# A change to a kernel

A Trainium2 kernel in raw Bass. Each change is traced through the code before it is run; then its result is given, and at the end why.

## The inputs

From the reference program:

~~~python
kernel_name = 'mk_seq_preln_d2_jaxref_r8_1d0784'
~~~

The reference program's inputs, by name, type and shape:

~~~text
L0_attn_x: float32 [2, 1024, 128]
L0_attn_Wq: float32 [128, 128]
L0_attn_Wk: float32 [128, 128]
L0_attn_Wv: float32 [128, 128]
L0_attn_Wo: float32 [128, 128]
L0_attn_W_gamma: float32 [16]
L0_attn_b_gamma: float32 [16]
L0_attn_W_lambda: float32 [16]
L0_attn_b_lambda: float32 [16]
L0_ffn_router_w: float32 [16, 128]
L0_ffn_bias: float32 [16]
L0_ffn_gate_w: float32 [16, 128, 128]
L0_ffn_up_w: float32 [16, 128, 128]
L0_ffn_down_w: float32 [16, 128, 128]
L0_ffn_sh_gate_w: float32 [128, 256]
L0_ffn_sh_up_w: float32 [128, 256]
L0_ffn_sh_down_w: float32 [256, 128]
L1_attn_A: float32 [128, 128]
L1_attn_B: float32 [128, 128]
L1_attn_C: float32 [128, 128]
L1_attn_gamma: float32 [128]
L1_attn_beta: float32 [128]
L1_ffn_q_w: float32 [128, 128]
L1_ffn_q_b: float32 [128]
L1_ffn_k_w: float32 [128, 64]
L1_ffn_k_b: float32 [64]
L1_ffn_v_w: float32 [128, 64]
L1_ffn_v_b: float32 [64]
L1_ffn_o_w: float32 [128, 128]
L1_ffn_o_b: float32 [128]
L1_ffn_router_w: float32 [128, 8]
L1_ffn_router_b: float32 [8]
L1_ffn_w1: float32 [8, 128, 256]
L1_ffn_b1: float32 [8, 256]
L1_ffn_w2: float32 [8, 256, 128]
L1_ffn_b2: float32 [8, 128]
~~~

## The kernel

This version passes the check below. Parts that the changes do not touch are left out, as marked.

~~~python
from contextlib import ExitStack
import concourse.bass as bass
from concourse import mybir
F32 = mybir.dt.float32
I32 = mybir.dt.int32
F16 = mybir.dt.float16
BF16 = mybir.dt.bfloat16
ALU = mybir.AluOpType
ACT = mybir.ActivationFunctionType
AX = mybir.AxisListType.X
B, T, D = 2, 1024, 128
P = 128
NT = B * T // P
TB = T // P
CH = 512
# ... lines 16 to 18 left out
WR = 4
SEG = 256
SEGS = T // SEG
H3, KPH = 16, 4
LAT = H3 * KPH
E1, TOPK = 8, 2
HG = 4
NHG = H3 // HG
# ... lines 27 to 29 left out
FIRST = "first"
class Chain:
    def __init__(self, eng, sem, base=0):
        self.eng, self.sem, self.base, self.n = eng, sem, base, 0
# ... lines 34 to 65 left out
MOMENTS = 3 + RSQRT
# ... lines 67 to 69 left out
def layer_norm(nc, link, dst, src, stats, small, done, n=NT):
    for i in range(n):
        ins = nc.vector.bn_stats(stats[:, i, :], src[:, i, :])
    link(ins)
    ln_moments(nc, link, stats, small)
    for i in range(n):
        nc.vector.tensor_scalar(dst[:, i, :], src[:, i, :], small[:, 0, i:i + 1], small[:, 1, i:i + 1],
                                ALU.subtract, ALU.mult).then_inc(done, 1)
# ... lines 78 to 80 left out
def build(nc, a, out):
    ctx = ExitStack()
    with ctx:
        def sb(name, shape, dt=F32):
            return ctx.enter_context(nc.sbuf_tensor(name, shape, dt))
        def sem(name):
            return ctx.enter_context(nc.semaphore(name))
        banks = ctx.enter_context(nc.psum_tensor("banks", [P, 8, 512], F32))
        ps = [banks[:, i, :] for i in range(8)]
        m = {
# ... lines 91 to 96 stand in the diff
            gated_recurrence(nc, own, a, m, g, ps)
        with ExitStack() as both:
            m["wt"] = both.enter_context(nc.sbuf_tensor("wt", [P, WR, 3, D], F32))
            m["comb"] = both.enter_context(nc.sbuf_tensor("comb", [P, NT, E0], F32))
            with ExitStack() as own:
                grouped_experts(nc, own, a, m, ps)
            with ExitStack() as own:
# ... lines 104 to 106 left out
def scoped(nc, own):
    def sb(name, shape, dt=F32):
        return own.enter_context(nc.sbuf_tensor(name, shape, dt))
    def sem(name):
        return own.enter_context(nc.semaphore(name))
    return sb, sem
def gated_recurrence(nc, own, a, m, g, ps):
    sb, sem = scoped(nc, own)
    x, xn, xT, stats, small, ident = (m[k] for k in ("x", "xn", "xT", "stats", "small", "ident"))
# ... lines 116 to 132 left out
    dve, xn_done, xT_ps, xT_done = sem("a_dve"), sem("a_xn"), sem("a_xT_ps"), sem("a_xT")
# ... lines 134 to 139 left out
    def spread(gate):
        return gate.rearrange("p i (h o) -> p (i h) o", o=1).broadcast_to([P, NT * H1, DK])
    with nc.Block() as block:
        @block.sync
        def _(sp):
# ... lines 145 to 147 left out
            for k, name in enumerate(("W_gamma", "b_gamma", "W_lambda", "b_lambda")):
                src = a[name].rearrange("(o h) -> o h", o=1)
                sp.dma_start(par[:, k, :], src.broadcast_to([P, H1])).then_inc(ld_p, 16)
        @block.scalar
        def _(act):
# ... lines 153 to 155 left out
            wo = a["WoT"].rearrange("(h j) e -> h j e", j=DK)
# ... lines 157 to 313 left out
def turn_tiles(nc, eng, ps, src, ident, ready, turned, first=0):
# ... lines 315 to 318 left out
    sb, sem = scoped(nc, own)
    x, xn, xT, stats, small, ident = (m[k] for k in ("x", "xn", "xT", "stats", "small", "ident"))
# ... lines 321 to 323 left out
    bias = sb("b_bias", [P, E0])
# ... lines 325 to 332 left out
    ld_c, ld_s, ld_w = sem("b_ld_c"), sem("b_ld_s"), [sem(f"b_ld_w{j}") for j in range(WR)]
    dve, xn_done, xT_ps, xT_done = sem("b_dve"), sem("b_xn"), sem("b_xT_ps"), sem("b_xT")
# ... lines 335 to 479 left out
def ranks(nc, link, out, val, beats, n):
    beats = beats[:, :, 0:n * n].rearrange("p t (i j) -> p t i j", j=n)
    for j in range(n):
        for lo, hi, op in ((0, j + 1, ALU.is_gt), (j + 1, n, ALU.is_ge)):
            if lo == n:
                continue
            ins = nc.vector.tensor_tensor(beats[:, :, lo:hi, j], val[:, :, j:j + 1].broadcast_to([P, NT, hi - lo]),
# ... lines 487 to 489 left out
def gelu_recurrence(nc, own, a, m, ps):
    sb, sem = scoped(nc, own)
    x, xn, xT, stats, small, ident = (m[k] for k in ("x", "xn", "xT", "stats", "small", "ident"))
# ... lines 493 to 507 left out
    cc = sb("c_cc", [P, 4, E0])
# ... lines 509 to 531 left out
    def chunks(engine, begin, turn, end):
# ... lines 533 to 538 left out
        with engine.Fori(0, ROUNDS - 1) as r:
            turn(SEGS - 1, r, "finished")
        turn(SEGS - 1, ROUNDS - 1, None)
    with nc.Block() as block:
        @block.sync
        def _(sp):
            for k, name in enumerate(("AT", "BT", "CT")):
# ... lines 546 to 551 stand in the diff
                    for j in range(WR):
                        sp.wait_ge(down_ps, c * (4 * E0) + f * (4 * WR) + 4 * (j + 1))
                        sp.dma_start(wt[:, j].rearrange("p m c -> p (m c)"),
                                     w[j, bass.ds(f, 1)].rearrange("o r c -> r (o c)")).then_inc(ld_w[j], 16)
        @block.scalar
        def _(act):
            nc.scalar.preload_act_table(ACT.Gelu)
            def begin(c):
                act.wait_ge(nxT_ps, c + 1)
                nc.scalar.copy(nxT[:, :, 0:SEG], ps[0][:].rearrange("p (b t) -> p b t", b=B)).then_inc(nxT_done, 1)
            def turn(c, r, beside):
                steps = c * SEG + r * RING
                tiles = c * (4 * E0) + r * (4 * WR)
                for s in range(RING):
# ... lines 566 to 569 left out
                    nc.scalar.activation(h1[:, s, :], z, ACT.Gelu, scale=1.0 / ZSCALE).then_inc(h1_done, 1)
# ... lines 571 to 678 left out
        def _(ve):
# ... lines 680 to 726 left out
            def finished_step(s, r):
                before = r * (2 * (MOMENTS + 1))
                for k, (stats_at, norm_at) in enumerate(((F_STATS, F_NORM), (F_STATS2, F_NORM2))):
# ... lines 730 to 736 left out
                    if stats_at <= s < stats_at + 4:
                        ins = nc.vector.bn_stats(stats4[:, s - stats_at, :], src(s - stats_at))
                        if s == stats_at + 3:
                            ins.then_inc(fm, 1)
                    elif stats_at + 4 <= s < norm_at:
                        step = s - stats_at - 4
# ... lines 743 to 767 left out
            for i in range(4):
                ins = nc.vector.bn_stats(stats4[:, i, :], tiles[i])
# ... lines 770 to 772 left out
            for i in range(4):
                ins = nc.vector.tensor_scalar(yn[:, i, :], tiles[i], small4[:, 0, i:i + 1], small4[:, 1, i:i + 1],
# ... lines 775 to 781 left out
def attention_experts(nc, own, a, m, ps, out):
    sb, sem = scoped(nc, own)
    e = {
# ... lines 785 to 789 left out
        "rb": sb("e_rb", [P, E1]),
        "ld_c": sem("e_ld_c"), "ld_w": [sem("e_ld_w0"), sem("e_ld_w1")],
    }
    with ExitStack() as inner:
        attention(nc, inner, a, m, ps, e)
    gelu_experts(nc, own, a, m, ps, e, out)
PARTS = 3
# ... lines 797 to 810 stand in the diff
    for h in range(H3):
        for t, parts in enumerate(TERMS):
            for side in range(2):
# ... lines 814 to 889 stand in the diff
                c = CHUNKS[q]
                act.wait_ge(xT_ps, 4 * q + 4)
                nc.scalar.copy(xT[:, CH * c:CH * c + CH], ps[c][:]).then_inc(xT_done, 1)
            def q_and_k(q):
# ... lines 894 to 939 stand in the diff
            for c in range(NC):
                act.wait_ge(mla_ps, c + 1)
                nc.scalar.activation(mla[:, CH * c:CH * c + CH], ps[4 + c][:], ACT.Identity, bias=col[:, 1:2]).then_inc(fin, 1)
# ... lines 943 to 959 stand in the diff
                for k in range(PARTS):
                    nc.gpsimd.tensor_copy(part[:, k, at], qk[:, at]).then_inc(split_b, 1)
                    if k < PARTS - 1:
# ... lines 963 to 989 stand in the diff
                c = CHUNKS[q]
                for i in range(4 * c, 4 * c + 4):
                    if i in NORMED:
                        pe.wait_ge(xn_done, NORMED.index(i) + 1)
                    nc.tensor.transpose(ps[c][:, P * (i % 4):P * (i % 4) + P], xn[:, i, :], ident[:]).then_inc(xT_ps, 1)
            def q_and_k(q):
                c = CHUNKS[q]
                pe.wait_ge(xT_done, q + 1)
# ... lines 998 to 1004 stand in the diff
                turn(q)
                q_and_k(q)
            for i in range(NT):
# ... lines 1008 to 1143 stand in the diff
                pe.wait_ge(aoT_done, c + 1)
                nc.tensor.matmul(ps[4 + c][:], wo[:], aoT[:, CH * c:CH * c + CH], start=True, stop=True).then_inc(mla_ps, 1)
# ... lines 1146 to 1152 stand in the diff
            ln_moments(nc, link, stats[:, 0:len(NORMED)], small[:, :, 0:len(NORMED)])
            for q, i in enumerate(NORMED):
                nc.vector.tensor_scalar(xn[:, i, :], x[:, i, :], small[:, 0, q:q + 1], small[:, 1, q:q + 1],
                                        ALU.subtract, ALU.mult).then_inc(xn_done, 1)
            for c in range(NC // B):
                ve.wait_ge(qk_done, CHUNKS.index(c) + 1)
                at = slice(CH * c, CH * c + CH)
                for k in range(PARTS):
                    nc.vector.tensor_copy(part[:, k, at], qk[:, at]).then_inc(split, 1)
# ... lines 1162 to 1235 stand in the diff
    mla, wt, b1, b2, rw, rb = (e[k] for k in ("mla", "wt", "b1", "b2", "rw", "rb"))
    ld_c, ld_w = e["ld_c"], e["ld_w"]
    b1e = sb("e_b1e", [P, 2, 2])
    rank = sb("e_rank", [P, NT, E1 * E1])
    rk = sb("e_rk", [P, NT, E1])
    pr = sb("e_pr", [P, NT, E1])
    tot = sb("e_tot", [P, NT])
# ... lines 1243 to 1245 left out
    dve, logit, arg, ex_done, comb_done = (sem("e_" + n) for n in ("dve", "logit", "arg", "ex", "comb"))
    cT_ps, cT_done, b_ps, b_in, h_ps, act_done, y_ps, acc_done = (
        sem("e_" + n) for n in ("cT_ps", "cT", "b_ps", "b_in", "h", "act", "y", "acc"))
    with nc.Block() as block:
# ... lines 1250 to 1263 left out
        def _(act):
# ... lines 1265 to 1271 left out
            def expert(n, k, turned=None):
                nc.scalar.copy(b1e[:, k], b1[:, bass.ds(n * 2, 2)]).then_inc(b_cur, 1)
                act.wait_ge(b_cur, n + 1)
                for c in range(NC):
                    act.wait_ge(y_ps, n * NC + (c + 1))
                    for h in range(2):
                        act.wait_ge(h_ps, n * (2 * NC) + (2 * c + h + 1))
                        nc.scalar.activation(act_[:, c % 2, h, :], ps[2 * (c % 2) + h][:], ACT.Gelu,
                                             bias=b1e[:, k, h:h + 1]).then_inc(act_done, 1)
# ... lines 1281 to 1288 left out
        def _(pe):
            pe.wait_ge(ld_c, 64)
            for i in range(NT):
                mm = nc.tensor.matmul(ps[6][:, E1 * i:E1 * i + E1], mla[:, P * i:P * i + P], rw[:], start=True, stop=True)
# ... lines 1293 to 1344 left out
        def _(ve):
# ... lines 1346 to 1369 left out
            def expert(n, last=False):
                for c in range(NC):
                    ve.wait_ge(y_ps, n * NC + (c + 3))
                    for i in range(4 * c, 4 * c + 4):
                        ins = nc.vector.scalar_tensor_tensor(out=x[:, i, :], in0=ps[4 + c % 2][:, P * (i % 4):P * (i % 4) + P],
# ... lines 1375 to 1377 left out
                    if last:
# ... lines 1379 to 1381 left out
                        nc.vector.tensor_tensor(xs, xs, ps[6 + c % 2][:], ALU.add).then_inc(b_in, 1)
# ... lines 1383 to 1385 left out
def kernel(**inputs):
# ... lines 1387 to 1391 left out
    arrays = {
        "x": i["L0_attn_x"],
        "WqT": i["L0_attn_Wq"].T, "WkT": i["L0_attn_Wk"].T, "WvT": i["L0_attn_Wv"].T, "WoT": i["L0_attn_Wo"].T,
        "W_gamma": i["L0_attn_W_gamma"], "b_gamma": i["L0_attn_b_gamma"],
        "W_lambda": i["L0_attn_W_lambda"], "b_lambda": i["L0_attn_b_lambda"],
        "ident": np.eye(128, dtype=np.float32),
        "AT": i["L1_attn_A"].T, "BT": i["L1_attn_B"].T, "CT": i["L1_attn_C"].T,
        "gamma": i["L1_attn_gamma"], "beta": i["L1_attn_beta"],
        "wqk": np.concatenate([i["L1_ffn_q_w"].reshape(128, 16, 8)[:, :, :4].reshape(128, 64), i["L1_ffn_k_w"]], axis=1),
# ... lines 1401 to 1408 stand in the diff
        "router0": i["L0_ffn_router_w"].T, "bias0": i["L0_ffn_bias"],
        "moe0": np.concatenate([
            np.concatenate([i["L0_ffn_gate_w"], i["L0_ffn_sh_gate_w"].reshape(128, 2, 128).transpose(1, 0, 2)]),
            np.concatenate([i["L0_ffn_up_w"], i["L0_ffn_sh_up_w"].reshape(128, 2, 128).transpose(1, 0, 2)]),
            np.concatenate([i["L0_ffn_down_w"], i["L0_ffn_sh_down_w"].reshape(2, 128, 128)])], axis=2),
    }
    arrays = {k: np.ascontiguousarray(v) for k, v in arrays.items()}
# ... lines 1416 to 1422 left out
~~~

## The check

Each version is built for the chip and then run in the instruction-level simulator with its race detector on. The run must end, and the outputs must be finite and agree with the reference within bounds. A version can fail by a data race, a semaphore race, a deadlock, NaN or inf, wrong values, a read of memory that it has not written, or a refusal by the build. The simulator fills memory that was never written with NaN and refuses most reads of bytes that still belong to an earlier tile.

## Change 1, to the kernel above

~~~diff
--- before.py
+++ after.py
@@ -91,6 +91,11 @@
             "x": sb("x", [P, NT, D]), "xn": sb("xn", [P, NT, D]), "xT": sb("xT", [P, B * T]),
             "stats": sb("stats", [P, NT, 6]), "small": sb("small", [P, 4, NT]),
             "ident": sb("ident", [P, P]), "banks": banks,
+        }
+        m["att"] = {
+            "wqk": sb("d_wqk", [P, P]), "wv": sb("d_wv", [P, LAT]), "wo": sb("d_wo", [LAT, D]), "col": sb("d_col", [P, 3]),
+            "vb": sb("d_vb", [P, LAT]), "sel": sb("d_sel", [P, NHG, 2, PARTS, P], BF16), "idb": sb("d_idb", [P, P], BF16),
+            "ld_c": sem("d_ldc"),
         }
         g = {"ld_x": [sem(f"ld_x{i}") for i in range(NC)], "ld_id": sem("ld_id")}
         with ExitStack() as own:
@@ -546,6 +551,13 @@
                 sp.dma_start(wABC[:, k, :], a[name]).then_inc(ld_a, 16)
             for k, name in enumerate(("gamma", "beta")):
                 sp.dma_start(gb[:, k, :], a[name].rearrange("(o e) -> o e", o=1).broadcast_to([P, D])).then_inc(ld_a, 16)
+            att = m["att"]
+            for dst, name in (("wqk", "wqk"), ("wv", "wv1"), ("wo", "wo1"), ("idb", "identb")):
+                sp.dma_start(att[dst][:], a[name]).then_inc(att["ld_c"], 16)
+            for k, name in enumerate(("bqk", "ob1", "rows")):
+                sp.dma_start(att["col"][:, k:k + 1], a[name].rearrange("(p o) -> p o", o=1)).then_inc(att["ld_c"], 16)
+            sp.dma_start(att["vb"][:], a["vb1"].rearrange("(o e) -> o e", o=1).broadcast_to([P, LAT])).then_inc(att["ld_c"], 16)
+            sp.dma_start(att["sel"][:].rearrange("p g s k c -> p (g s k c)"), a["sel"]).then_inc(att["ld_c"], 16)
             w = a["moe0"][0:E0].rearrange("(f k) r c -> k f r c", k=WR)
             with nc.sync.Fori(0, SEGS - 1) as c:
                 with nc.sync.Fori(0, E0 // WR) as f:
@@ -797,14 +809,17 @@
 TERMS = ((0, 0), (0, 1), (1, 0), (1, 1), (0, 2), (2, 0))
 MAX_ROW = len(TERMS) * KPH
 GROUPS = B * NHG
-UNITS = HG * TB
-AHEAD = 8
-PIECES = 4
-PIECE = T // PIECES
+HALVES = 2 * GROUPS
+UNITS = 16
+ALL_UNITS = HALVES * UNITS
+LAG = 20
+PV_LAG = 3
+NE = 16
+EXP_BANKS = 3
 NM = 1 + 2 * PARTS
+ATT_LOADS = 16 * 9
 TURN_AT = 6
-MAX_AT = UNITS - 2
-READ = 2 * PIECES
+T_END = ALL_UNITS + LAG + TURN_AT
 def selections():
     import numpy as np
     sel = np.zeros((2, H3, KPH, NHG, 2, PARTS, HG, 32), np.float32)
@@ -814,76 +829,88 @@
                 for k in range(KPH):
                     sel[side, h, k, h // HG, side, parts[side], h % HG, t * KPH + k] = 1
     return sel.reshape(P, NHG * 2 * PARTS * P)
+SPREADS = [(n, side, h) for n in range(GROUPS) for side in (1, 0) for h in range(2)]
+def half_of(unit):
+    g, u = unit // UNITS, unit % UNITS
+    return g, g // 2, g % 2, u
+def pair_uses():
+    maxima, turns, n = {}, {}, 0
+    for t in range(T_END):
+        if t < ALL_UNITS:
+            maxima[t] = n
+            n += 1
+        g = (t - LAG - UNITS - TURN_AT) / UNITS
+        if g >= 0 and g == int(g):
+            turns[int(g)] = n
+            n += 1
+    turns[HALVES - 1] = n
+    return maxima, turns
+def slot_uses():
+    spreads, rows, exps, n = {}, {}, {}, 0
+    for i in range(4):
+        spreads[i] = n
+        n += 1
+    for t in range(ALL_UNITS + LAG):
+        i = spread_at(t)
+        if i:
+            spreads[i] = n
+            n += 1
+        unit = t - LAG
+        if unit >= 0:
+            for j in range(2):
+                exps[2 * unit + j] = n
+                n += 1
+        if unit >= -1 and (unit + 1) % UNITS == 0 and unit + 1 < ALL_UNITS:
+            rows[(unit + 1) // UNITS] = n
+            n += 1
+    return spreads, rows, exps
+def spread_at(t):
+    i = 4 + t if t < LAG else 4 + LAG + (t - LAG) // 2 if (t - LAG) % 2 == 0 else 0
+    return i if i < len(SPREADS) else 0
 def attention(nc, own, a, m, ps, e):
     sb, sem = scoped(nc, own)
     x, xn, xT, stats, small, ident = (m[k] for k in ("x", "xn", "xT", "stats", "small", "ident"))
     banks, mla = m["banks"], e["mla"]
+    wqk, wv, wo, col, vb, sel, idb = (m["att"][k] for k in ("wqk", "wv", "wo", "col", "vb", "sel", "idb"))
+    ld_c = m["att"]["ld_c"]
     NORMED = seg_tiles(SEGS - 1)
     CHUNKS = (0, 2, 1, 3)
     assert not [i for i in NORMED if i // 4 in CHUNKS[:2]]
-    wqk = sb("d_wqk", [P, P])
-    wv = sb("d_wv", [P, LAT])
-    wo = sb("d_wo", [LAT, D])
-    col = sb("d_col", [P, 3 + HG])
-    vb = sb("d_vb", [P, LAT])
-    sel = sb("d_sel", [P, NHG, 2, PARTS, P], BF16)
-    idb = sb("d_idb", [P, P], BF16)
     qk = sb("d_qk", [P, B * T])
     part = sb("d_part", [P, PARTS, B * T], BF16)
     vall = sb("d_vall", [P, GROUPS, TB, HG, KPH])
     vs = sb("d_vs", [P, 2, TB, HG, 32])
     rows = sb("d_rows", [P, 2, GROUPS, T], BF16)
-    km = sb("d_km", [P, 2, HG, T], BF16)
-    qh = sb("d_qh", [P, 2, HG, T], BF16)
-    qm = sb("d_qm", [P, 2, T], BF16)
-    mx = sb("d_mx", [P, 2, TB, HG])
-    mtop = sb("d_mtop", [P, TB, HG])
-    mrow = sb("d_mrow", [P, TB, HG, 32], BF16)
-    NE = 2 * HG
-    ex = sb("d_ex", [P, NE, T])
-    ot = sb("d_ot", [P, T])
-    rs = sb("d_rs", [P, TB, HG])
+    qm = sb("d_qm", [P, 2, CH], BF16)
+    mx = sb("d_mx", [P, 2, 2, 4, HG])
+    mtop = sb("d_mtop", [P, 4, HG])
+    mrow = sb("d_mrow", [P, 2, 4, HG, 32], BF16)
+    ex = sb("d_ex", [P, NE, CH])
+    ot = sb("d_ot", [P, 2, CH])
+    rs = sb("d_rs", [P, 4, HG])
     ao = sb("d_ao", [P, NT, LAT])
     aoT = xT[0:LAT]
-    ld_c, dve, xn_done, xT_ps, xT_done = (sem("d_" + n) for n in ("ldc", "dve", "xn", "xT_ps", "xT"))
+    dve, xn_done, xT_ps, xT_done = (sem("d_" + n) for n in ("dve", "xn", "xT_ps", "xT"))
     qk_ps, qk_done, split, v_ps, v_done, hs_in = (sem("d_" + n) for n in ("qk_ps", "qk", "split", "v_ps", "v", "hs"))
     split_b, rest_b = sem("d_split_b"), sem("d_rest_b")
-    r_ps, r_out, km_done, qh_done, vs_done = (sem("d_" + n) for n in ("r_ps", "r_out", "km", "qh", "vs"))
-    s_ps, s_max, qm_ps, qm_out = (sem("d_" + n) for n in ("s_ps", "smax", "qm_ps", "qm_out"))
-    e_ps, e_done, pv, ot_done, ot_ps, ao_done = (sem("d_" + n) for n in ("e_ps", "e", "pv", "ot", "ot_ps", "ao"))
-    aoT_ps, aoT_done, mla_ps, fin = (sem("d_" + n) for n in ("aoT_ps", "aoT", "mla_ps", "fin"))
-    ready, mdve, rs_done = sem("d_ready"), sem("d_mdve"), sem("d_rs")
-    aov = ao[:].rearrange("p (b s) (g c) -> p b g s c", b=B, g=NHG)
-    SPREADS = [(n, side, h) for n in range(GROUPS) for side in (1, 0) for h in range(2)]
-    def bank_of(i):
-        return ps[2 + i % 6]
-    def groups(engine, body):
-        body(0, 0, False, 2)
-        body(1, 1, FIRST, 2)
-        with engine.Fori(1, GROUPS // 2 - 1) as f:
-            for k in range(2):
-                body(f * 2 + k, k, True, 2)
-        body(GROUPS - 2, 0, True, 1)
-        body(GROUPS - 1, 1, True, 0)
+    vs_done, ready, mrow_done, rs_done = (sem("d_" + n) for n in ("vs", "ready", "mrow", "rs"))
+    pair_ps, pair_out, slot_ps, slot_out = (sem("d_" + n) for n in ("pair_ps", "pair_out", "slot_ps", "slot_out"))
+    pv, ot_done, aoT_ps, aoT_done, mla_ps, fin = (sem("d_" + n) for n in ("pv", "ot", "aoT_ps", "aoT", "mla_ps", "fin"))
+    MAXIMA, TURNS = pair_uses()
+    SPREAD, QROWS, EXPS = slot_uses()
+    def slot(n):
+        return ps[4 + n % EXP_BANKS]
+    def pair(n):
+        return 2 * (n % 2)
     with nc.Block() as block:
         @block.sync
         def _(sp):
-            sp.dma_start(wqk[:], a["wqk"]).then_inc(ld_c, 16)
-            sp.dma_start(wv[:], a["wv1"]).then_inc(ld_c, 16)
-            sp.dma_start(wo[:], a["wo1"]).then_inc(ld_c, 16)
-            sp.dma_start(col[:, 0:1], a["bqk"].rearrange("(p o) -> p o", o=1)).then_inc(ld_c, 16)
-            sp.dma_start(col[:, 1:2], a["ob1"].rearrange("(p o) -> p o", o=1)).then_inc(ld_c, 16)
-            sp.dma_start(col[:, 2:3 + HG], a["rows"]).then_inc(ld_c, 16)
-            sp.dma_start(vb[:], a["vb1"].rearrange("(o e) -> o e", o=1).broadcast_to([P, LAT])).then_inc(ld_c, 16)
-            sp.dma_start(sel[:].rearrange("p g s k c -> p (g s k c)"), a["sel"]).then_inc(ld_c, 16)
-            sp.dma_start(idb[:], a["identb"]).then_inc(ld_c, 16)
             w = a["moe1"].rearrange("(f k) r c -> k f r c", k=2)
             for k in range(2):
                 sp.dma_start(e["wt"][:, k].rearrange("p m c -> p (m c)"), w[k, 0]).then_inc(e["ld_w"][k], 16)
             for dst, src in ((e["rw"][:], a["router1"]), (e["b1"][:], a["b1T"]), (e["b2"][:], a["b2"]),
                              (e["rb"][:], a["rb1"].rearrange("(o e) -> o e", o=1).broadcast_to([P, E1]))):
                 sp.dma_start(dst, src).then_inc(e["ld_c"], 16)
-        LOADS = 16 * 9
         @block.scalar
         def _(act):
             def turned(q):
@@ -894,46 +921,50 @@
                 c = CHUNKS[q]
                 act.wait_ge(qk_ps, q + 1)
                 nc.scalar.activation(qk[:, CH * c:CH * c + CH], ps[4 + c][:], ACT.Identity, bias=col[:, 0:1]).then_inc(qk_done, 1)
+            act.wait_ge(ld_c, ATT_LOADS)
             turned(0)
             turned(1)
-            act.wait_ge(ld_c, LOADS)
             q_and_k(0)
             q_and_k(1)
             for q in (2, 3):
                 turned(q)
                 q_and_k(q)
             nc.scalar.preload_act_table(ACT.Exp)
-            for i, (n, side, h) in enumerate(SPREADS):
-                act.wait_ge(r_ps, i + 1)
+            def spread(i):
+                n, side, h = SPREADS[i]
+                act.wait_ge(slot_ps, SPREAD[i] + 1)
                 dst = rows[:, side, n, CH * h:CH * h + CH]
                 if side:
-                    nc.scalar.activation(dst, bank_of(i)[:], ACT.Identity, bias=col[:, 2:3]).then_inc(r_out, 1)
+                    nc.scalar.activation(dst, slot(SPREAD[i])[:], ACT.Identity, bias=col[:, 2:3]).then_inc(slot_out, 1)
                 else:
-                    nc.scalar.copy(dst, bank_of(i)[:]).then_inc(r_out, 1)
-            def q_rows(n, k, h):
-                act.wait_ge(qm_ps, n * 2 + (h + 1))
-                nc.scalar.copy(qm[:, k, CH * h:CH * h + CH], ps[h][:]).then_inc(qm_out, 1)
-            def take_outputs(n, h):
-                act.wait_ge(pv, n * (TB * PIECES) + (READ + (TB - 1) * PIECES + 2 * (h + 1)))
-                nc.scalar.copy(ot[:, CH * h:CH * h + CH], ps[6 + h][:]).then_inc(ot_done, 1)
-            def group(n, k, before, after):
-                for u in range(UNITS):
-                    if after and u >= MAX_AT:
-                        q_rows(n + 1, 1 - k, u - MAX_AT)
-                    act.wait_ge(e_ps, n * UNITS + (u + 1))
-                    if u % HG == 0:
-                        act.wait_ge(pv, n * (TB * PIECES) + ((u // HG - 2) * PIECES + PIECES + READ))
-                    nc.scalar.activation(ex[:, u % NE, :], banks[:, 2 + 2 * (u % 2):4 + 2 * (u % 2), :].rearrange("p k c -> p (k c)"),
-                                         ACT.Exp, scale=0.5).then_inc(e_done, 1)
-                    if before and u in (2, 3):
-                        if before is not FIRST:
-                            act.wait_ge(ot_ps, n * 2 + (u - 5))
-                        take_outputs(n - 1, u - 2)
-            for h in range(2):
-                q_rows(0, 0, h)
-            groups(nc.scalar, group)
-            for h in range(2):
-                take_outputs(GROUPS - 1, h)
+                    nc.scalar.copy(dst, slot(SPREAD[i])[:]).then_inc(slot_out, 1)
+            def q_rows(g):
+                act.wait_ge(slot_ps, QROWS[g] + 1)
+                nc.scalar.copy(qm[:, g % 2, :], slot(QROWS[g])[:]).then_inc(slot_out, 1)
+            def exponent(op):
+                act.wait_ge(slot_ps, EXPS[op] + 1)
+                if op % HG == 0 and op >= NE:
+                    act.wait_ge(pv, op // HG - NE // HG + 1)
+                nc.scalar.activation(ex[:, op % NE, :], slot(EXPS[op])[:], ACT.Exp, scale=0.5).then_inc(slot_out, 1)
+            def take_outputs(g):
+                act.wait_ge(pv, TB * g + TB)
+                if g >= 2:
+                    act.wait_ge(pair_ps, TURNS[g - 2] + 1)
+                nc.scalar.copy(ot[:, g % 2, :], ps[7][:]).then_inc(ot_done, 1)
+            for i in range(4):
+                spread(i)
+            for t in range(ALL_UNITS + LAG):
+                if spread_at(t):
+                    spread(spread_at(t))
+                unit = t - LAG
+                if unit >= 0:
+                    exponent(2 * unit)
+                    exponent(2 * unit + 1)
+                    if unit % UNITS == PV_LAG and unit >= UNITS:
+                        take_outputs(unit // UNITS - 1)
+                if unit >= -1 and (unit + 1) % UNITS == 0 and unit + 1 < ALL_UNITS:
+                    q_rows((unit + 1) // UNITS)
+            take_outputs(HALVES - 1)
             for c in range(NC):
                 act.wait_ge(aoT_ps, 4 * c + 4)
                 nc.scalar.copy(aoT[:, CH * c:CH * c + CH], ps[c][0:LAT, :]).then_inc(aoT_done, 1)
@@ -943,17 +974,7 @@
         @block.gpsimd
         def _(pool):
             nc.gpsimd.memset(vs[:], 1.0).then_inc(vs_done, 1)
-            nc.gpsimd.memset(mrow[:].rearrange("p s h c -> p (s h c)"), 0.0).then_inc(ready, 1)
-            pool.wait_ge(xn_done, len(NORMED))
-            lastv = lambda t: t[:].rearrange("p (b c q) d -> p c b q d", b=B, q=SEG // P)[:, SEGS - 1]
-            nc.gpsimd.tensor_tensor(lastv(x), lastv(x), lastv(xn), ALU.add).then_inc(hs_in, 1)
-            def one_head_rows(dst, side, n, done):
-                for hh in range(HG):
-                    src = rows[:, side, bass.ds(n, 1), :].rearrange("p o t -> p (o t)")
-                    nc.gpsimd.tensor_tensor(dst[:, hh, :], src, col[:, 3 + hh:4 + hh].broadcast_to([P, T]), ALU.mult).then_inc(done, 1)
-            def values_of(n, k):
-                src = vall[:, bass.ds(n, 1)].rearrange("p o s h k -> p (o s) h k")
-                nc.gpsimd.tensor_copy(vs[:, k, :, :, 0:KPH], src).then_inc(vs_done, 1)
+            nc.gpsimd.memset(mrow[:].rearrange("p k s h c -> p (k s h c)"), 0.0).then_inc(ready, 1)
             for c in range(NC // B, NC):
                 pool.wait_ge(qk_done, CHUNKS.index(c) + 1)
                 at = slice(CH * c, CH * c + CH)
@@ -963,27 +984,34 @@
                         pool.wait_ge(split_b, PARTS * (c - NC // B) + k + 1)
                         nc.gpsimd.tensor_tensor(qk[:, at], qk[:, at], part[:, k, at], ALU.subtract).then_inc(rest_b, 1)
                         pool.wait_ge(rest_b, (PARTS - 1) * (c - NC // B) + k + 1)
-            pool.wait_ge(ld_c, LOADS)
-            pool.wait_ge(r_out, 4)
-            one_head_rows(km[:, 0], 1, 0, km_done)
-            pool.wait_ge(r_out, 8)
-            one_head_rows(qh[:, 1], 0, 1, qh_done)
+            pool.wait_ge(xn_done, len(NORMED))
+            lastv = lambda t: t[:].rearrange("p (b c q) d -> p c b q d", b=B, q=SEG // P)[:, SEGS - 1]
+            nc.gpsimd.tensor_tensor(lastv(x), lastv(x), lastv(xn), ALU.add).then_inc(hs_in, 1)
+            def values_of(n):
+                if n >= 2:
+                    pool.wait_ge(pv, 2 * TB * (n - 1))
+                nc.gpsimd.tensor_copy(vs[:, n % 2, :, :, 0:KPH], vall[:, n]).then_inc(vs_done, 1)
+            def maxima_to_rows(g):
+                part_of = lambda p: mrow[:, g % 2, :, :, MAX_ROW + p]
+                pool.wait_ge(pair_out, MAXIMA[UNITS * g + UNITS - 1] + 1)
+                if g >= 2:
+                    pool.wait_ge(slot_ps, QROWS[g - 2] + 1)
+                nc.gpsimd.tensor_tensor(mtop[:], mx[:, g % 2, 0], mx[:, g % 2, 1], ALU.max).then_inc(mrow_done, 1)
+                pool.wait_ge(mrow_done, NM * g + 1)
+                nc.gpsimd.tensor_scalar(mtop[:], mtop[:], -1.0, None, ALU.mult).then_inc(mrow_done, 1)
+                for p in range(PARTS):
+                    pool.wait_ge(mrow_done, NM * g + 2 * p + 2)
+                    nc.gpsimd.tensor_copy(part_of(p), mtop[:]).then_inc(mrow_done, 1)
+                    if p < PARTS - 1:
+                        pool.wait_ge(mrow_done, NM * g + 2 * p + 3)
+                        nc.gpsimd.tensor_tensor(mtop[:], mtop[:], part_of(p), ALU.subtract).then_inc(mrow_done, 1)
             pool.wait_ge(v_done, B)
             pool.wait_ge(vs_done, 1)
-            values_of(0, 0)
-            def group(n, k, more):
-                if more:
-                    pool.wait_ge(s_ps, n * (2 * UNITS) + 2 * UNITS)
-                    one_head_rows(qh[:, k], 0, n + 2, qh_done)
-                pool.wait_ge(e_ps, n * UNITS + 1)
-                one_head_rows(km[:, 1 - k], 1, n + 1, km_done)
-                pool.wait_ge(pv, n * (TB * PIECES) + (READ + 1))
-                values_of(n + 1, 1 - k)
-            pool.wait_ge(r_out, len(SPREADS))
-            with nc.gpsimd.Fori(0, GROUPS // 2 - 1) as f:
-                for k in range(2):
-                    group(f * 2 + k, k, True)
-            group(GROUPS - 2, 0, False)
+            pool.wait_ge(ready, 1)
+            for g in range(HALVES):
+                if g % 2 == 0:
+                    values_of(g // 2)
+                maxima_to_rows(g)
         @block.tensor
         def _(pe):
             def turn(q):
@@ -998,7 +1026,7 @@
                 nc.tensor.matmul(ps[4 + c][:], wqk[:], xT[:, CH * c:CH * c + CH], start=True, stop=True).then_inc(qk_ps, 1)
             turn(0)
             turn(1)
-            pe.wait_ge(ld_c, LOADS)
+            pe.wait_ge(ld_c, ATT_LOADS)
             q_and_k(0)
             q_and_k(1)
             for q in (2, 3):
@@ -1008,136 +1036,102 @@
                 nc.tensor.matmul(ps[i // 8][:, LAT * (i % 8):LAT * (i % 8) + LAT], xT[:, P * i:P * i + P], wv[:],
                                  start=True, stop=True).then_inc(v_ps, 1)
             pe.wait_ge(qk_done, NC)
+            def take_slot(n):
+                if n >= EXP_BANKS:
+                    pe.wait_ge(slot_out, n - EXP_BANKS + 1)
+            def take_pair(n):
+                if n >= 2:
+                    pe.wait_ge(pair_out, n - 1)
             def spread(i):
                 n, side, h = SPREADS[i]
                 c = (n // NHG) * T + CH * h
-                if i >= 6:
-                    pe.wait_ge(r_out, i - 5)
+                take_slot(SPREAD[i])
                 if SPREADS[i - 1][0] == NHG - 1 and n == NHG:
                     pe.wait_ge(split_b, PARTS * NC // B)
                 for k in range(PARTS):
                     if i < 4:
                         pe.wait_ge(split, PARTS * (c // CH) + k + 1)
-                    mm = nc.tensor.matmul(bank_of(i)[:], sel[:, n % NHG, side, k, :], part[:, k, c:c + CH],
+                    mm = nc.tensor.matmul(slot(SPREAD[i])[:], sel[:, n % NHG, side, k, :], part[:, k, c:c + CH],
                                           start=(k == 0), stop=(k == PARTS - 1))
-                mm.then_inc(r_ps, 1)
-            def scores(n, k, u, h, seen=None):
-                if seen is None and n is not FIRST:
-                    seen = n * (2 * UNITS) + (2 * u + h - 1)
-                if seen is not None:
-                    pe.wait_ge(s_max, seen)
-                nc.tensor.matmul(ps[h][:], qh[:, k, u % HG, P * (u // HG):P * (u // HG) + P],
-                                 rows[:, 1, bass.ds(0 if n is FIRST else n, 1), CH * h:CH * h + CH].rearrange("p o t -> p (o t)"),
-                                 start=True, stop=True).then_inc(s_ps, 1)
-            def scores_beside(n, k, u, after, h, seen=None):
-                if u + AHEAD < UNITS:
-                    if after >= 1:
-                        scores(n + 1, 1 - k, u + AHEAD, h, seen)
-                elif after >= 2:
-                    if u + AHEAD == UNITS and h == 0:
-                        pe.wait_ge(qh_done, n * HG + 3 * HG)
-                    scores(n + 2, k, u + AHEAD - UNITS, h, seen)
-            def q_and_max(n, h, seen):
-                pe.wait_ge(mdve, n * NM + NM)
-                pe.wait_ge(s_max, seen)
-                nc.tensor.matmul(ps[h][:], idb[:], rows[:, 0, bass.ds(n, 1), CH * h:CH * h + CH].rearrange("p o t -> p (o t)"),
+                mm.then_inc(slot_ps, 1)
+            def scores(unit):
+                g, n, qh, u = half_of(unit)
+                tile, heads, kh = u // 4, u // 2 % 2, u % 2
+                use = MAXIMA[unit]
+                take_pair(use)
+                if u == 0 and qh == 0:
+                    pe.wait_ge(slot_out, SPREAD[4 * n + 3] + 1)
+                at = CH * qh + P * tile
+                for j in range(2):
+                    r = 32 * (2 * heads + j)
+                    mm = nc.tensor.matmul(ps[pair(use) + j][:], rows[r:r + 32, 0, n, at:at + P],
+                                          rows[r:r + 32, 1, n, CH * kh:CH * kh + CH], start=True, stop=True,
+                                          tile_position=(r, 0))
+                mm.then_inc(pair_ps, 1)
+            def q_and_max(g):
+                pe.wait_ge(mrow_done, NM * g + NM)
+                take_slot(QROWS[g])
+                out = slot(QROWS[g])
+                nc.tensor.matmul(out[:], idb[:], rows[:, 0, g // 2, CH * (g % 2):CH * (g % 2) + CH],
                                  start=True, stop=False, skip_group_check=True)
                 for i in range(4):
-                    mm = nc.tensor.matmul(ps[h][:, P * i:P * i + P], mrow[:, 4 * h + i].rearrange("p h c -> p (h c)"), idb[:],
+                    mm = nc.tensor.matmul(out[:, P * i:P * i + P], mrow[:, g % 2, i].rearrange("p h c -> p (h c)"), idb[:],
                                           start=False, stop=True, skip_group_check=True)
-                mm.then_inc(qm_ps, 1)
-            def weights(n, k, u, before):
-                tt, hh = u // HG, u % HG
-                if u >= 2 or before:
-                    pe.wait_ge(e_done, n * UNITS + (u - 1))
-                for h in range(2):
-                    mm = nc.tensor.matmul(ps[2 + 2 * (u % 2) + h][:], km[:, k, hh, P * tt:P * tt + P],
-                                          qm[:, k, CH * h:CH * h + CH], start=True, stop=True)
-                mm.then_inc(e_ps, 1)
-            def values(n, k, v):
-                tt, piece = v // PIECES, v % PIECES
-                if piece == 0:
-                    pe.wait_ge(e_done, n * UNITS + HG * (tt + 1))
-                c = PIECE * piece
-                for hh in range(HG):
-                    mm = nc.tensor.matmul(ps[6 + c // CH][32 * hh:32 * hh + 32, c % CH:c % CH + PIECE], vs[:, k, tt, hh, :],
-                                          ex[:, (HG * tt + hh) % NE, c:c + PIECE],
-                                          start=(tt == 0 and c % CH == 0), stop=(tt == TB - 1),
-                                          tile_position=(0, 32 * hh), skip_group_check=True)
+                mm.then_inc(slot_ps, 1)
+            def weights(unit):
+                g, n, qh, u = half_of(unit)
+                at = P * (u // 2)
+                if u == 0:
+                    pe.wait_ge(slot_out, QROWS[g] + 1)
+                for j in range(2):
+                    r = 32 * (2 * (u % 2) + j)
+                    use = EXPS[2 * unit + j]
+                    take_slot(use)
+                    nc.tensor.matmul(slot(use)[:], rows[r:r + 32, 1, n, at:at + P], qm[r:r + 32, g % 2, :],
+                                     start=True, stop=True, tile_position=(r, 0)).then_inc(slot_ps, 1)
+            def values(k):
+                g, tt = k // TB, k % TB
+                n = g // 2
+                pe.wait_ge(slot_out, EXPS[HG * k + HG - 1] + 1)
+                if tt == 0:
+                    pe.wait_ge(vs_done, n + 2)
+                    if g:
+                        pe.wait_ge(ot_done, g)
+                for piece in range(2):
+                    c = 256 * piece
+                    for hh in range(HG):
+                        mm = nc.tensor.matmul(ps[7][32 * hh:32 * hh + 32, c:c + 256], vs[:, n % 2, tt, hh, :],
+                                              ex[:, (HG * k + hh) % NE, c:c + 256], start=(tt == 0 and piece == 0),
+                                              stop=(tt == TB - 1), tile_position=(0, 32 * hh), skip_group_check=True)
                 mm.then_inc(pv, 1)
-            def values_beside(n, k, u, before):
-                if u < PIECES:
-                    if before:
-                        values(n - 1, 1 - k, UNITS - PIECES + u)
-                    return
-                if u == PIECES:
-                    pe.wait_ge(vs_done, n + 2)
-                if before and u in (PIECES, PIECES + 2):
-                    pe.wait_ge(ot_done, n * 2 - 1 + (u - PIECES) // 2)
-                values(n, k, u - PIECES)
-            def turn_outputs(n, h, seen):
-                pe.wait_ge(ot_done, n * 2 + (h + 1))
-                pe.wait_ge(s_max, seen)
-                for i in range(TB // 2):
-                    mm = nc.tensor.transpose(ps[h][:, P * i:P * i + P], ot[:, CH * h + P * i:CH * h + P * i + P], ident[:])
-                mm.then_inc(ot_ps, 1)
-            def group(n, k, before, after):
-                for u in range(UNITS):
-                    if u == 0:
-                        pe.wait_ge(qm_out, n * 2 + 2)
-                        pe.wait_ge(km_done, n * HG + HG)
-                    turns = before and TURN_AT <= u < TURN_AT + 2
-                    if not turns and not (after and u >= MAX_AT):
-                        scores_beside(n, k, u, after, 0)
-                        weights(n, k, u, before)
-                        scores_beside(n, k, u, after, 1)
-                        values_beside(n, k, u, before)
-                        continue
-                    at = u - (TURN_AT if turns else MAX_AT)
-                    if after == 2 or (after and u + AHEAD < UNITS):
-                        seen = n * (2 * UNITS) + (2 * UNITS + 2 * (u + AHEAD))
-                    else:
-                        seen = GROUPS * 2 * UNITS
-                    if at == 0:
-                        scores_beside(n, k, u, after, 1, seen)
-                    if turns:
-                        turn_outputs(n - 1, at, seen if at == 0 else seen - 1)
-                    else:
-                        q_and_max(n + 1, at, seen if at == 0 else seen - 1)
-                    weights(n, k, u, before)
-                    if at == 1:
-                        scores_beside(n, k, u, after, 0, seen)
-                    values_beside(n, k, u, before)
-                    if turns:
-                        pe.wait_ge(ao_done, n * 2 + (at - 1))
-                    else:
-                        pe.wait_ge(qm_out, n * 2 + (3 + at))
-                    scores_beside(n, k, u, after, at, seen)
+            def turn_outputs(g):
+                use = TURNS[g]
+                pe.wait_ge(ot_done, g + 1)
+                take_pair(use)
+                for i in range(4):
+                    mm = nc.tensor.transpose(ps[pair(use)][:, P * i:P * i + P], ot[:, g % 2, P * i:P * i + P], ident[:])
+                mm.then_inc(pair_ps, 1)
             for i in range(4):
                 spread(i)
-            pe.wait_ge(qh_done, HG)
             pe.wait_ge(v_done, B)
-            done = 4
-            for u in range(UNITS):
-                for h in range(2):
-                    scores(FIRST if u == 0 else 0, 0, u, h)
-                while done < len(SPREADS) and done < 4 + (u + 1):
-                    spread(done)
-                    done += 1
-            pe.wait_ge(qh_done, 2 * HG)
-            pe.wait_ge(ready, 1)
-            for u in range(AHEAD):
-                for h in range(2):
-                    scores(1, 1, u, h)
-            for h in range(2):
-                q_and_max(0, h, 2 * (UNITS + AHEAD))
-            pe.wait_ge(r_out, len(SPREADS))
-            groups(nc.tensor, group)
-            for v in range(UNITS - PIECES, UNITS):
-                values(GROUPS - 1, 1, v)
-            for h in range(2):
-                turn_outputs(GROUPS - 1, h, GROUPS * 2 * UNITS)
-            pe.wait_ge(ao_done, GROUPS * 2)
+            for t in range(T_END):
+                unit = t - LAG
+                if t < ALL_UNITS:
+                    scores(t)
+                if spread_at(t):
+                    spread(spread_at(t))
+                if 0 <= unit < ALL_UNITS:
+                    weights(unit)
+                if unit >= -1 and (unit + 1) % UNITS == 0 and unit + 1 < ALL_UNITS:
+                    q_and_max((unit + 1) // UNITS)
+                done = unit - PV_LAG
+                if done >= 0 and done % 2 == 1 and done < ALL_UNITS:
+                    values(done // 2)
+                g = (unit - UNITS - TURN_AT) / UNITS
+                if g >= 0 and g == int(g):
+                    turn_outputs(int(g))
+            turn_outputs(HALVES - 1)
+            pe.wait_ge(pair_out, TURNS[HALVES - 1] + 1)
             for i in range(NT):
                 nc.tensor.transpose(ps[i // 4][0:LAT, P * (i % 4):P * (i % 4) + P], ao[:, i, :], ident[:]).then_inc(aoT_ps, 1)
             for c in range(NC):
@@ -1146,7 +1140,6 @@
         @block.vector
         def _(ve):
             link = Chain(ve, dve)
-            nc.vector.memset(rs[:], 0.0).then_inc(pv, READ)
             for q, i in enumerate(NORMED):
                 ins = nc.vector.bn_stats(stats[:, q, :], x[:, i, :])
             link(ins)
@@ -1162,74 +1155,40 @@
                     if k < PARTS - 1:
                         ve.wait_ge(split, PARTS * c + k + 1)
                         link(nc.vector.tensor_tensor(qk[:, at], qk[:, at], part[:, k, at], ALU.subtract))
-                if c == 1:
-                    ve.wait_ge(ld_c, LOADS)
-                    for b in range(B):
-                        ve.wait_ge(v_ps, NT)
-                        nc.vector.tensor_tensor(vall[:, NHG * b:NHG * b + NHG].rearrange("p g s h k -> p s g (h k)"),
-                                                ps[b][:].rearrange("p (s g e) -> p s g e", s=TB, g=NHG),
-                                                vb[:].rearrange("p (o g e) -> p o g e", o=1, g=NHG).broadcast_to([P, TB, NHG, HG * KPH]),
-                                                ALU.add).then_inc(v_done, 1)
-                    ve.wait_ge(r_out, 4)
-                    for hh in range(HG):
-                        nc.vector.tensor_scalar(qh[:, 0, hh, :], rows[:, 0, 0, :], col[:, 3 + hh:4 + hh], None,
-                                                ALU.mult).then_inc(qh_done, 1)
-            def maximum(n, u, h, place):
-                ve.wait_ge(s_ps, n * (2 * UNITS) + (2 * u + place + 1))
-                nc.vector.tensor_reduce(mx[:, h, u // HG, u % HG:u % HG + 1], ps[h][:], AX, ALU.max).then_inc(s_max, 1)
-            def maximum_beside(n, u, after, h, place):
-                if u + AHEAD < UNITS:
-                    if after >= 1:
-                        maximum(n + 1, u + AHEAD, h, place)
-                elif after >= 2:
-                    maximum(n + 2, u + AHEAD - UNITS, h, place)
-            def maxima_to_rows(n, step):
-                part_of = lambda p: mrow[:, :, :, MAX_ROW + p]
-                if step == 0:
-                    ve.wait_ge(s_max, n * (2 * UNITS) + 2 * UNITS)
-                    ins = nc.vector.tensor_tensor(mtop[:], mx[:, 0], mx[:, 1], ALU.max)
-                else:
-                    ve.wait_ge(mdve, n * NM + step)
-                    if step == 1:
-                        ins = nc.vector.tensor_scalar(mtop[:], mtop[:], -1.0, None, ALU.mult)
-                    elif step % 2 == 0:
-                        ins = nc.vector.tensor_copy(part_of(step // 2 - 1), mtop[:])
-                    else:
-                        ins = nc.vector.tensor_tensor(mtop[:], mtop[:], part_of(step // 2 - 1), ALU.subtract)
-                ins.then_inc(mdve, 1)
-                if step == 0:
-                    ve.wait_ge(mdve, n * NM + 1)
-            def outputs(n, h):
-                ve.wait_ge(ot_ps, n * 2 + (h + 1))
-                o = ps[h][:].rearrange("p (s q c) -> p s q c", s=4, q=HG)
-                r = rs[:, 4 * h:4 * h + 4, :]
-                nc.vector.reciprocal(r, o[:, :, :, KPH]).then_inc(rs_done, 1)
-                ve.wait_ge(rs_done, n * 2 + (h + 1))
-                dst = aov[:, bass.ds(n // NHG, 1), bass.ds(n % NHG, 1), 4 * h:4 * h + 4, :]
-                nc.vector.tensor_tensor(dst.rearrange("p a c s (q k) -> p (a c s) q k", q=HG), o[:, :, :, 0:KPH],
-                                        r.rearrange("p s (q o) -> p s q o", o=1).broadcast_to([P, 4, HG, KPH]),
-                                        ALU.mult).then_inc(ao_done, 1)
-            def group(n, k, before, after):
-                for u in range(UNITS):
-                    if after and 0 <= u + AHEAD - UNITS < NM:
-                        maxima_to_rows(n + 1, u + AHEAD - UNITS)
-                    swapped = (before and u == TURN_AT) or (after and u == MAX_AT)
-                    for place, h in enumerate((1, 0) if swapped else (0, 1)):
-                        if before and place == 1 and TURN_AT <= u < TURN_AT + 2:
-                            outputs(n - 1, u - TURN_AT)
-                        maximum_beside(n, u, after, h, place)
-            ve.wait_ge(ready, 1)
-            for u in range(UNITS):
-                for h in range(2):
-                    maximum(0, u, h, h)
-            for step in range(NM):
-                maxima_to_rows(0, step)
-            for u in range(AHEAD):
-                for h in range(2):
-                    maximum(1, u, h, h)
-            groups(nc.vector, group)
-            for h in range(2):
-                outputs(GROUPS - 1, h)
+            ve.wait_ge(ld_c, ATT_LOADS)
+            for b in range(B):
+                ve.wait_ge(v_ps, NT)
+                nc.vector.tensor_tensor(vall[:, NHG * b:NHG * b + NHG].rearrange("p g s h k -> p s g (h k)"),
+                                        ps[b][:].rearrange("p (s g e) -> p s g e", s=TB, g=NHG),
+                                        vb[:].rearrange("p (o g e) -> p o g e", o=1, g=NHG).broadcast_to([P, TB, NHG, HG * KPH]),
+                                        ALU.add).then_inc(v_done, 1)
+            def maximum(unit):
+                g, n, qh, u = half_of(unit)
+                tile, heads, kh = u // 4, u // 2 % 2, u % 2
+                use = MAXIMA[unit]
+                ve.wait_ge(pair_ps, use + 1)
+                if u == 0 and g >= 2:
+                    ve.wait_ge(mrow_done, NM * (g - 2) + 1)
+                nc.vector.tensor_reduce(mx[:, g % 2, kh, tile, 2 * heads:2 * heads + 2], banks[:, pair(use):pair(use) + 2, :],
+                                        AX, ALU.max).then_inc(pair_out, 1)
+            def outputs(g):
+                use = TURNS[g]
+                ve.wait_ge(pair_ps, use + 1)
+                o = ps[pair(use)][:].rearrange("p (s q c) -> p s q c", s=4, q=HG)
+                nc.vector.reciprocal(rs[:], o[:, :, :, KPH]).then_inc(rs_done, 1)
+                ve.wait_ge(rs_done, g + 1)
+                n, i = g // 2, TB * (g // 2 // NHG) + 4 * (g % 2)
+                dst = ao[:, i:i + 4, HG * KPH * (n % NHG):HG * KPH * (n % NHG) + HG * KPH]
+                nc.vector.tensor_tensor(dst.rearrange("p s (q k) -> p s q k", q=HG), o[:, :, :, 0:KPH],
+                                        rs[:].rearrange("p s (q o) -> p s q o", o=1).broadcast_to([P, 4, HG, KPH]),
+                                        ALU.mult).then_inc(pair_out, 1)
+            for t in range(T_END):
+                if t < ALL_UNITS:
+                    maximum(t)
+                g = (t - LAG - UNITS - TURN_AT) / UNITS
+                if g >= 0 and g == int(g):
+                    outputs(int(g))
+            outputs(HALVES - 1)
 def gelu_experts(nc, own, a, m, ps, e, out):
     sb, sem = scoped(nc, own)
     x, ident = m["x"], m["ident"]
@@ -1401,8 +1360,7 @@
         "bqk": np.concatenate([i["L1_ffn_q_b"].reshape(16, 8)[:, :4].reshape(64), i["L1_ffn_k_b"]]),
         "wv1": i["L1_ffn_v_w"], "vb1": i["L1_ffn_v_b"], "wo1": i["L1_ffn_o_w"][:LAT], "ob1": i["L1_ffn_o_b"],
         "sel": selections().astype(mb.dt.np(mb.dt.bfloat16)), "identb": np.eye(128).astype(mb.dt.np(mb.dt.bfloat16)),
-        "rows": np.stack([np.tile(np.isin(np.arange(32), MAX_ROW + np.arange(PARTS)), HG)]
-                         + [np.arange(P) // 32 == h for h in range(HG)], axis=1).astype(np.float32),
+        "rows": np.tile(np.isin(np.arange(32), MAX_ROW + np.arange(PARTS)), HG).astype(np.float32),
         "moe1": np.concatenate([i["L1_ffn_w1"], i["L1_ffn_w2"].reshape(8, 2, 128, 128).transpose(0, 2, 1, 3).reshape(8, 128, 256)], axis=2),
         "b1T": i["L1_ffn_b1"].reshape(16, 128).T, "b2": i["L1_ffn_b2"],
         "router1": i["L1_ffn_router_w"], "rb1": i["L1_ffn_router_b"],
~~~

### Trace

1. Hunks in order.
- `build`: `m["att"]` (wqk, wv, wo, col [P,3], vb, sel, idb, semaphore `ld_c`) is allocated in the outermost scope.
- `gelu_recurrence` sync: nine DMAs into those tensors.
- Constants: 16 half-groups of 16 units, LAG 20, NE 16, three slot banks.
- Schedule functions: `pair_uses`, `slot_uses`, `spread_at`.
- Attention buffers: km and qh go; qm, mx, mrow and ot are double buffered.
- ACT: spread, q_rows, exponent, take_outputs on `slot_ps`/`slot_out`, bank 7.
- Pool: maxima_to_rows moves here; one_head_rows goes.
- PE: row-tiled scores and weights, column-tiled values.
- DVE: one reduction over two banks, and `outputs`.
- Host: `rows` becomes one vector of 128.

2. Loads. Do nine DMAs match `ATT_LOADS = 16 * 9`? Four direct, three columns, vb and sel make 9, so 144. ACT, PE and DVE each wait for 144 before reading wqk, bias, sel or vb. Pool no longer reads col. `a["rows"]` is 1-D with 128 elements, which fits `"(p o) -> p o"`. No scope reuses these bytes, since they live beside `x`.

3. Space. The longer life adds about 512+256+512+12+256+6144+256 bytes, under 8 KiB per partition, to the three earlier phases. Their allocations are mostly left out, so no total can be formed. Attention itself shrinks: km and qh (16 KiB each) go and vs stays at 8 KiB.

4. Slot order. `slot_uses` numbers spreads 0..3 as 0..3, then per t: spread, two exponents, q rows. PE runs `spread`, `weights`, `q_and_max`; ACT runs `spread`, `exponent` twice, `q_rows`. At t=0 both do spread 4. At t=19 both do spread 23, then row 0, since unit is -1. At t=20 both do spread 24, then ops 0 and 1. Spread 31 is t=34. The last is unit 255 at t=275, and unit+1=256 is excluded everywhere. `take_slot(n)` waits for n-2, which is use n-3 drained. Banks 4..6 held q/k results, drained by `qk_done` NC. The numbering agrees.

5. Pair order. At each t the maximum comes first, then a turn when (t-42)/16 is whole. First turn is at t=42, g=0; g=14 is at t=266; T_END is 282, so g=15 is outside and gets the final number. PE and DVE both use this order and end with `HALVES - 1`. `take_pair(n)` waits `pair_out` n-1, so use n-2 is drained. First pair (banks 0,1) held v, and `pe.wait_ge(v_done, B)` precedes it. Banks 2,3 were drained under `xT_done` 4.

6. Row tiles. Could two different row tiles write one bank at once, the collision that the Trainium skill's PSUM page describes? Scores j=0 and j=1 go to `ps[pair(use) + j]`, different banks, and a reuse waits for DVE. Weights use a fresh slot per head, and a reuse waits for ACT. Values use K=128 column tiles in bank 7, on disjoint partitions, which the same page permits. One increment on the second score matmul is enough, because matmuls complete in program order.

7. Score contents. K=32 rows r..r+31 hold one head's 24 term rows plus rows 24..26. On the query side those last are zero, because sel is zero there, so the maximum is clean. Keys have ones there from `col[:, 2:3]`. qm gets the negative maximum from mrow at `MAX_ROW + p`; the rest of mrow is zeros. The head sum is unchanged by dropping the masked copies. Group n's first score waits `slot_out >= SPREAD[4n+3]+1`; later halves follow it on PE.

8. Maxima on Pool. For g=0: the max gives `mrow_done` 1, negate 2, copy 3, subtract 4, copy 5, subtract 6, copy 7; waits are 1, 2, 3, 4, 5, 6. `q_and_max` waits for 7. For g=5 the base is 35 and the waits run 36 to 41. Each dependent Pool step has a wait. mx reuse: DVE at u=0, g>=2 waits `NM*(g-2)+1`. mrow reuse: Pool waits `slot_ps >= QROWS[g-2]+1`. All its operands are SBUF, so the GpSimd ban on PSUM is respected. The zero memset is ordered by `ready`.

9. Exponent ring. Op 16 overwrites slot 0, last read by values(0). Wait: 16//4-4+1 = 1, right. Op 508: 127-4+1 = 124, reader k=123 gives 124. values(k) runs on PE at unit 2k+4, while ACT first needs it at unit 2k+8, so no cycle appears. values(k) waits for op 4k+3, whose unit is 2k+1.

10. Bank 7. The start flag is set only at tt=0, piece 0. It clears the quadrant's bits over the bank, so piece 1 overwrites, then both accumulate. ACT copies half g after `pv >= 8g+8`, at unit 16(g+1)+3; PE delivers that at unit 16(g+1)+2. PE's next start, at unit 16(g+1)+4, waits `ot_done` g+1. For the last half, values(127) is at unit 258, t=278, inside T_END. ot reuse waits for `TURNS[g-2]+1`, issued by PE far earlier.

11. vs. The memset gives `vs_done` 1 and group n gives n+2. For n=2 Pool waits pv 16, which closes all of group 0. PE reaches that at t=54, and at that point Pool has already finished halves 2 and 3 only if maxima through t=63 exist. Correction: Pool reaches values_of(2) after half 3, which needs t=63, so pv 16 is already past. DVE at t=64 needs half 2, handled before. PE's next need for half 4 is t=83. No deadlock.

12. qm. q_rows(g) overwrites the half of g-2; its wait on `slot_ps` implies that all earlier weights on PE finished. `weights` at u=0 waits for the copy. Good.

13. Outputs. Unit 2k+(hh//2) heads match vs index hh; the query half is g%2. ao index `TB*(n//4)+4*(g%2)` covers tiles 0..15, with columns 16*(n%4). Column KPH is the row sum, since vs holds ones there. The final transposes wait for `TURNS[15]+1`. Banks 4..7 for the last product are drained by ACT before `aoT_done`.

14. Early Pool/DVE. Spread 16 at t=12 waits `split_b` 6, produced after `qk_done` only. DVE's v addition follows both splits; PE waits for it only after spreads 0..3, which need just splits and ACT. The moved x+xn add keeps its `xn_done` wait.

15. Weighing. No fault was found. The riskiest access is the exponent's overwrite of `ex`, closed by `act.wait_ge(pv, op // HG - NE // HG + 1)`. What remains open is space in the earlier phases and whether the builder accepts a 32-row tile position with 128 columns. The forecast is that it passes.

Verdict before the run: it passes the check (chance of passing: 82 in 100).

### Result

The version was refused by the build.

~~~text
AssertionError: tensor_tensor on nc.gpsimd: max with in0 dt.float32, in1 dt.float32 and out dt.float32 has no Pool-engine datapath: with a floating-point out the Pool engine runs only pow, or add, subtract and mult on floating-point inputs (neuron-cc: NCC_IBIR766 "the Pool engine only supports pow/add/subtract/mult for float TensorTensor", or NCC_IXCG966 / NCC_IXCG083 when in0 is a 32- or 64-bit integer); use nc.vector.tensor_tensor
  line 806, in attention_experts: attention(nc, inner, a, m, ps, e)
  line 974, in attention: @block.gpsimd
  line 1014, in _: maxima_to_rows(g)
  line 999, in maxima_to_rows: nc.gpsimd.tensor_tensor(mtop[:], mx[:, g % 2, 0], mx[:, g % 2, 1], ALU.max).then_inc(mrow_done, 1)
~~~

## Trying a fix

The build refuses `ALU.max` between float32 tensors on Pool, which takes only pow, add, subtract and mult there. Change 1 moved the row maxima to Pool, and the first instruction of `maxima_to_rows` there joins the two key halves of `mx` by a maximum into `mtop`. Negation, copies and subtractions remain permitted forms. The repair has to form that maximum on the vector engine, after all 16 reductions of half g have landed. Since `mtop` is a single buffer, it must also follow Pool's seventh step on half g-1, count `NM * g`. Pool then starts at count `NM * g + 1`, so the numbering stays. Placing it behind unit 15 of each half keeps the other six steps on Pool. No other printed Pool instruction uses a maximum.

~~~diff
--- before.py
+++ after.py
@@ -994,8 +994,6 @@
             def maxima_to_rows(g):
                 part_of = lambda p: mrow[:, g % 2, :, :, MAX_ROW + p]
-                pool.wait_ge(pair_out, MAXIMA[UNITS * g + UNITS - 1] + 1)
                 if g >= 2:
                     pool.wait_ge(slot_ps, QROWS[g - 2] + 1)
-                nc.gpsimd.tensor_tensor(mtop[:], mx[:, g % 2, 0], mx[:, g % 2, 1], ALU.max).then_inc(mrow_done, 1)
                 pool.wait_ge(mrow_done, NM * g + 1)
                 nc.gpsimd.tensor_scalar(mtop[:], mtop[:], -1.0, None, ALU.mult).then_inc(mrow_done, 1)
@@ -1172,4 +1170,9 @@
                 nc.vector.tensor_reduce(mx[:, g % 2, kh, tile, 2 * heads:2 * heads + 2], banks[:, pair(use):pair(use) + 2, :],
                                         AX, ALU.max).then_inc(pair_out, 1)
+                if u == UNITS - 1:
+                    ve.wait_ge(pair_out, use + 1)
+                    if g >= 1:
+                        ve.wait_ge(mrow_done, NM * g)
+                    nc.vector.tensor_tensor(mtop[:], mx[:, g % 2, 0], mx[:, g % 2, 1], ALU.max).then_inc(mrow_done, 1)
             def outputs(g):
                 use = TURNS[g]
~~~

The refused instruction leaves Pool, and `mrow_done` still gains seven counts a half: one from the vector engine, then six from Pool, each ordered behind the last. The new wait at the end of half g needs Pool's half g-1. For Pool's half 2m that needs `pv` 16(m-1), reached by PE at t = 32m-10, before the vector engine waits at 32m+31, so no cycle arises. Space in the earlier phases, or another refusal hidden by this one, remains the main risk. Chance of passing: 77 in 100.

The patched version failed with a data race.

~~~text
RaceCondition: Single-core race (core 0)
WRITE(d_rs) without proper synchronization with prior op READ(d_rs) which is DVE instruction #2633, but this WRITE is only synchronized with DVE instructions through #2632.
Prior Instruction I-11031 : DVE TensorTensor wait:S[d_rs]>=15 out=[dt.float32@d_ao_set+560:[[1024, 128], [64, 4], [1, 16]]] in=[dt.float32@banks_set:[[4096, 128], [32, 16], [1, 4]], dt.float32@d_rs_set:[[16, 128], [1, 16], [0, 4]]] op=AluOpType.mult  update:S[d_pair_out]++1
Current Instruction I-11033 : DVE Reciprocal wait:S[d_pair_ps]>=272 out=[dt.float32@d_rs_set:[[16, 128], [1, 16]]] in=[dt.float32@banks_set+1028:[[4096, 128], [32, 16]]]  update:S[d_rs]++1
~~~

### A second try, on top of the first

The first refusal is gone: the version builds and runs to the last half-group, where a second fault that it hid shows. The message says that the reciprocal writing `rs` is ordered behind vector instruction 2632, while the multiply #2633 still reads `rs`. That multiply belongs to `outputs(14)`, use 270 of the pairs (256 maxima and 14 turns precede it). `outputs(15)` is use 271; its wait of 272 on `pair_ps` leads back through `take_pair(271)` only to `pair_out` 270, which counts uses 0 to 269. Elsewhere maxima lie between two turns and cover the multiply; after t=255 none remain. Change 1 set this off with one `rs` for both halves. Before the reciprocal, `outputs` needs `pair_out` at `use`, which counts every earlier pair use, the previous multiply included.

~~~diff
--- before.py
+++ after.py
@@ -1178,4 +1178,5 @@
                 use = TURNS[g]
                 ve.wait_ge(pair_ps, use + 1)
+                ve.wait_ge(pair_out, use)
                 o = ps[pair(use)][:].rearrange("p (s q c) -> p s q c", s=4, q=HG)
                 nc.vector.reciprocal(rs[:], o[:, :, :, KPH]).then_inc(rs_done, 1)
~~~

Every increment of `pair_out` comes from the vector engine, one per use in numbered order, so the count `use` is reached by instructions already issued and cannot deadlock. For use 271 it includes the multiply of use 270, which closes the race on `rs`. The run had already passed the other half-groups. What remains unseen is the tail: the last transposes, the output product, the experts and the comparison of values. Chance of passing: 87 in 100.

The patched version passed the check.

The last run confirms both repairs for the check; the patched version was not run on a chip. The patch cures the fault on `rs`, with more order than needed at turns 0 to 13: each reciprocal now also waits for the reduction just before it. Of the first patch, `ve.wait_ge(mrow_done, NM * g)` is already implied through `q_and_max(g - 1)` on PE. The joining maximum leaves Pool, which keeps the other six steps.

## Why change 1 failed

The refusal comes from the instruction's form: by the message, a float `tensor_tensor` on Pool may be pow, add, subtract or mult, so `maxima_to_rows(0)` stops the build before any order of events matters. Before the change the same maximum stood on `nc.vector`, which kept it legal.

The second fault is one of order. A compute write over a buffer needs a wait or an explicit drain that covers its last reader, on the same engine too; program order alone did not satisfy the check. A two-bank rotation hands back a count that leaves out the use immediately before, so it covers a reader only while other uses lie between. Before the change, `r = rs[:, 4 * h:4 * h + 4, :]` gave the two consecutive last turns different bytes of `rs`.

On a chip. The build refuses this version, so no program exists and nothing reaches a chip.

The trace in hindsight. Step 8 went wrong. It counted the semaphores of the moved chain correctly (waits 1 to 6 for half 0, 36 to 41 for half 5), then closed legality with "All its operands are SBUF, so the GpSimd ban on PSUM is respected." It checked memory and never checked the operation on its engine. The diff showed the max leaving `nc.vector` for `nc.gpsimd` with default-F32 tensors. The other Pool `tensor_tensor` calls printed for the failing version are add and subtract, and the one the change removed was mult; this one is the only max.

Step 13 checked what `outputs` writes to `ao` and not what orders the reuse of `rs`. Step 5 had the facts: its schedule ends with a turn outside the loop, and the wait of `take_pair` covers the uses only up to the one before the previous. Turns 14 and 15 are consecutive pair uses, and the second run failed there.

Steps 3 and 15 left space and the 32-row tile position open; the patched version built and passed with both. Step 15's list of what remains open left out the two faults that the runs found, and its forecast was wrong.

To carry over. When an elementwise instruction moves from the Vector engine to Pool, check its ALU operation together with its dtypes, and not only that its operands avoid PSUM. By the message, a float `tensor_tensor` with max is refused there. When a buffer's reuse rests on another resource's rotation, check any two uses of the buffer with too few other uses of the rotation between them; here those were the last two, with none between.
